# A change to a kernel

A Trainium2 kernel in Tile for eight cores. Each change is traced through the code before it is run; then its result is given, and at the end why.

## The inputs

From the reference program:

~~~python
kernel_name = 'mk_adj_resnorm_d2_adj_r2_90cfc2'
~~~

The reference program's inputs, by name, type and shape, before any split over the cores:

~~~text
x: bfloat16 [4096, 128]
adj: bfloat16 [4096, 4096]
L0_gnn_x2: bfloat16 [4096, 128]
L0_gnn_eps1: bfloat16 [1]
L0_gnn_eps2: bfloat16 [1]
L0_gnn_W1: bfloat16 [3, 128, 128]
L0_gnn_b1: bfloat16 [3, 128]
L0_gnn_W2: bfloat16 [3, 128, 128]
L0_gnn_b2: bfloat16 [3, 128]
L0_gnn_Wm: bfloat16 [128, 256]
L0_gnn_bm: bfloat16 [128]
L1_gnn_gcn_w: bfloat16 [128, 128]
L1_gnn_gcn_b: bfloat16 [128]
L1_gnn_ln_g: bfloat16 [128]
L1_gnn_ln_b: bfloat16 [128]
L1_gnn_w_in: bfloat16 [128, 512]
L1_gnn_conv_w: bfloat16 [256, 4]
L1_gnn_conv_b: bfloat16 [256]
L1_gnn_w_xp: bfloat16 [256, 40]
L1_gnn_w_dt: bfloat16 [8, 256]
L1_gnn_b_dt: bfloat16 [256]
L1_gnn_A_log: bfloat16 [256, 16]
L1_gnn_D_skip: bfloat16 [256]
L1_gnn_w_out: bfloat16 [256, 128]
~~~

## The kernel

This version passes the check below.

~~~python
from contextlib import ExitStack
import concourse.bass as bass
from concourse import mybir
from concourse.libnrt import ArmIdentity
from concourse.masks import make_identity
from concourse.replica_groups import get_dma_mask_from_physical
BF = mybir.dt.bfloat16
F32 = mybir.dt.float32
AF = mybir.ActivationFunctionType
ALU = mybir.AluOpType
GROUP = [list(range(8))]
N = 4096
KB = 32
NS = 2
W = 259
OD, EV = 2, 131
EPS = 1e-5
ARMS = {}
for _k in range(512):
    _a = ArmIdentity(_k, n=512)
    ARMS[(_a.node_id_4, _a.logical)] = _a.pa
def to_first(arm):
    rank = arm.logical % 8
    cores = [ARMS[(arm.node_id_4, arm.logical - rank + r)] for r in range(8)]
    return rank, cores[0], [get_dma_mask_from_physical(c.phys, cores[0].phys) for c in cores]
def input_shard_spec():
    return {}
def kernel(tc, ins, outs):
    nc = tc.nc
    out = outs[0]
    pid_s = nc.sync.partition_id()
    pid_v = nc.vector.partition_id()
    ET = mybir.EngineType
    with (
        tc.tile_pool(name="cst", bufs=1) as cst,
        tc.tile_pool(name="big", bufs=1) as big,
        tc.tile_pool(name="wk", bufs=2) as wk,
        tc.tile_pool(name="ps", bufs=1, space=bass.MemoryType.PSUM) as ps,
        ExitStack() as late,
        tc.manual_schedule(engines={ET.PE, ET.Activation, ET.DVE, ET.Pool, ET.SP}),
    ):
        early = ExitStack()
        st1 = early.enter_context(tc.tile_pool(name="st1", bufs=1))
        ps1 = early.enter_context(tc.tile_pool(name="ps1", bufs=1, space=bass.MemoryType.PSUM))
        def mm(o, l, r, st=True, sp=True):
            nc.tensor.matmul(o, l, r, start=st, stop=sp)
        nc.scalar.preload_act_table_set("natural_log_exp_and_others")
        adj = ins["adj"]
        adj_v = adj[:, :].rearrange("(b p two) k -> b two p k", p=128, two=2)
        adj_n = [st1.tile([128, N], BF, name="adjn", bufs=4) for _ in range(2 * NS)]
        def load_adj(i, pieces, which=None):
            w = N // pieces
            for c in which or range(pieces):
                nc.sync.dma_start(
                    out=adj_n[i][:, c * w:(c + 1) * w],
                    in_=adj_v[bass.ds(pid_s + (i // 2) * 8, 1), i % 2, :, c * w:(c + 1) * w].rearrange("u p k -> (u p) k"),
                )
        xk = st1.tile([128, 16, 2, 128], BF, name="xk")
        x2k = st1.tile([128, 16, 2, 128], BF, name="x2k")
        halo = st1.tile([6, N], BF, name="halo")
        def load_x(t, name):
            v = ins[name][:, :].rearrange("(b p two) f -> p b two f", p=128, two=2)
            for c in range(4):
                nc.sync.dma_start(out=t[:, 4 * c:4 * c + 4], in_=v[:, 4 * c:4 * c + 4])
        load_adj(0, 4)
        wrap = nc.sync.snap((pid_s * 256 + (N - 3)) % N)
        nc.sync.dma_start(out=halo[0:3, :], in_=adj[bass.ds(wrap, 3), :])
        nc.sync.dma_start(out=halo[3:6, :], in_=adj[bass.ds(pid_s * 256 + 2045, 3), :])
        load_x(xk, "x")
        load_adj(1, 4)
        load_x(x2k, "L0_gnn_x2")
        load_adj(2, 4, (0, 1))
        w_nat = cst.tile([128, 8, 128], BF, name="w_nat")
        for t, name in enumerate(("L0_gnn_W1", "L0_gnn_W2")):
            nc.sync.dma_start(out=w_nat[:, 3 * t:3 * t + 3, :], in_=ins[name][:, :, :].rearrange("l o f -> o l f"))
        nc.sync.dma_start(out=w_nat[:, 6:8, :], in_=ins["L0_gnn_Wm"][:, :].rearrange("o (t f) -> o t f", t=2))
        load_adj(2, 4, (2, 3))
        load_adj(3, 2)
        ident = cst.tile([128, 128], BF, name="ident")
        make_identity(nc, ident[:])
        gd = nc.gpsimd.dma_start
        bcol_b = cst.tile([128, 9], BF, name="bcol_b")
        for t, name in enumerate(("L0_gnn_eps1", "L0_gnn_eps2")):
            gd(out=bcol_b[:, 6 + t:7 + t], in_=ins[name][:].rearrange("(u o) -> u o", u=1).to_broadcast([128, 1]))
        for t, name in enumerate(("L0_gnn_b1", "L0_gnn_b2")):
            gd(out=bcol_b[:, 3 * t:3 * t + 3], in_=ins[name][:, :].rearrange("l o -> o l"))
        bm_b = cst.tile([128, 128], BF, name="bm_b")
        gd(out=bm_b[:], in_=ins["L0_gnn_bm"][:].rearrange("(u o) -> u o", u=1).to_broadcast([128, 128]))
        gd(out=bcol_b[:, 8:9], in_=ins["L1_gnn_gcn_b"][:].rearrange("(p o) -> p o", o=1))
        OFF_CB, OFF_DT = 0, 256
        brow = cst.tile([128, 512], BF, name="brow")
        nc.vector.memset(brow[:], 0.0)
        junk0 = ps.tile([128, 512], F32, name="junk0", tag="c", bufs=2)
        for _ in range(8):
            mm(junk0[:], brow[:, 0:128], brow[:])
        w_xp = cst.tile([128, 2, 40], BF, name="w_xp")
        gd(out=w_xp[:], in_=ins["L1_gnn_w_xp"][:, :].rearrange("(a p) k -> p a k", p=128))
        w_in = cst.tile([128, 512], BF, name="w_in")
        gd(out=w_in[:], in_=ins["L1_gnn_w_in"][:, :])
        cw_b = cst.tile([128, 2, 4], BF, name="cw_b")
        w_dt = cst.tile([8, 256], BF, name="w_dt")
        alog_b = cst.tile([128, 4], BF, name="alog_b")
        gcn_w = cst.tile([128, 128], BF, name="gcn_w")
        lng_b = cst.tile([128, 2], BF, name="lng_b")
        dsk_b = cst.tile([128, 2], BF, name="dsk_b")
        w_out = cst.tile([128, 2, 128], BF, name="w_out")
        nc.sync.dma_start(out=cw_b[:], in_=ins["L1_gnn_conv_w"][:, :].rearrange("(a p) k -> p a k", p=128))
        nc.sync.dma_start(out=w_dt[:], in_=ins["L1_gnn_w_dt"][:, :])
        alog_v = ins["L1_gnn_A_log"][:, :].rearrange("(a c h d) n -> c (d n) a h", a=2, c=8, h=2)
        for a in range(2):
            nc.sync.dma_start(out=alog_b[:, 2 * a:2 * a + 2], in_=alog_v[bass.ds(pid_s, 1), :, a, :].rearrange("u p h -> (u p) h"))
        for o, name in ((OFF_CB, "L1_gnn_conv_b"), (OFF_DT, "L1_gnn_b_dt")):
            nc.sync.dma_start(out=brow[0:1, o:o + 256], in_=ins[name][:].rearrange("(u o) -> u o", u=1))
        nc.sync.dma_start(out=gcn_w[:], in_=ins["L1_gnn_gcn_w"][:, :])
        for t, name in enumerate(("L1_gnn_ln_g", "L1_gnn_ln_b")):
            nc.sync.dma_start(out=lng_b[:, t:t + 1], in_=ins[name][:].rearrange("(p o) -> p o", o=1))
        nc.sync.dma_start(out=dsk_b[:], in_=ins["L1_gnn_D_skip"][:].rearrange("(a p) -> p a", p=128))
        nc.sync.dma_start(out=w_out[:], in_=ins["L1_gnn_w_out"][:, :].rearrange("(a p) o -> p a o", p=128))
        ones = cst.tile([128, 256], BF, name="ones")
        nc.vector.memset(ones[:], 1.0)
        mean_m = cst.tile([128, 128], BF, name="mean_m")
        nc.vector.memset(mean_m[:], 1.0 / 128)
        eighth = cst.tile([128, 128], BF, name="eighth")
        nc.vector.memset(eighth[:], 0.125)
        c40 = cst.tile([128, 1], F32, name="c40")
        nc.vector.memset(c40[:], 40.0)
        hmask = cst.tile([128, 8], F32, name="hmask")
        nc.vector.memset(hmask[:], 1.0)
        nc.vector.memset(hmask[:, 0:1], 0.0)
        SW = 4 + NS * 1024
        states = [cst.tile([128, SW], BF, name=f"state{q}") for q in range(4)]
        for q in range(4):
            nc.gpsimd.memset(states[q][:], 0.0)
        CW, BW = 516, 4098
        cb = cst.tile([128, 6 * CW + NS * BW], BF, name="cb")
        BO = [2 * CW, 4 * CW + BW]
        SL = [0, CW, 2 * CW + BW, 3 * CW + BW, 4 * CW + 2 * BW, 5 * CW + 2 * BW]
        CO = [[SL[i] for i in o] for o in ((1, 0, 2, 3), (4, 5, 3, 2))]
        bs = [cb[:, o:o + 2048].rearrange("p (r e m) -> p r e m", r=8, e=2) for o in BO]
        cs = [cb[:, o + 2048:o + 4096].rearrange("p (e r m) -> p e r m", e=2, r=8) for o in BO]
        for o in SL:
            nc.vector.memset(cb[:, o:o + 1], 0.0)
            nc.vector.memset(cb[:, o + 513:o + 514], 0.0)
        for j in range(NS):
            nc.vector.memset(cb[:, BO[j] + 4096:BO[j] + BW], 0.0)
        xs_dt = [cst.tile([128, 8, 128], BF, name=f"xsdt{j}") for j in range(NS)]
        for t in xs_dt:
            nc.vector.memset(t[64:128].rearrange("p r m -> p (r m)"), 0.0)
        xs_du = [cst.tile([32, 8, 256], BF, name=f"xsdu{j}") for j in range(NS)]
        hm = cst.tile([128, 1], F32, name="hm")
        cen_m = cst.tile([128, 128], BF, name="cen_m")
        w_t = cst.tile([128, 8, 128], BF, name="w_t")
        bcol = cst.tile([128, 9], F32, name="bcol")
        xb = cst.tile([128, NS, 2, 128], BF, name="xb")
        def setup_l0():
            nc.vector.tensor_copy(hm[:], hmask[:, bass.ds(pid_v, 1)])
            nc.vector.tensor_tensor(cen_m[:], ident[:], mean_m[:], ALU.subtract)
            pt = ps.tile([128, 8, 128], BF, name="pt", tag="c", bufs=2)
            for i in range(8):
                nc.tensor.transpose(pt[:, i, :], w_nat[:, i, :], ident[:])
            nc.scalar.copy(w_t[:], pt[:])
        def setup_cols():
            nc.vector.tensor_copy(bcol[:], bcol_b[:])
            nc.vector.tensor_scalar(bcol[:, 6:8], bcol[:, 6:8], 2.0, None, ALU.add)
        def setup_res():
            for j in range(NS):
                nc.vector.tensor_tensor(
                    xb[:, j], xk[:, bass.ds(pid_v + 8 * j, 1)].rearrange("p u two f -> p (u two) f"),
                    bm_b[:].unsqueeze(1).to_broadcast([128, 2, 128]), ALU.add)
        e0 = cst.tile([128, 4, 128], BF, name="e0")
        e1 = cst.tile([128, 4, 128], BF, name="e1")
        es = cst.tile([128, 4, 128], BF, name="es")
        sel8 = cst.tile([8, 128], BF, name="sel8")
        rsel = cst.tile([128, 2, 4, 128], BF, name="rsel")
        a_sc = cst.tile([128, 4], F32, name="a_sc")
        mrow = cst.tile([128, W], BF, name="mrow")
        nc.vector.memset(mrow[:], 0.0)
        lnb_m = cst.tile([128, W], BF, name="lnb_m")
        lng = cst.tile([128, 2], F32, name="lng")
        dsk = cst.tile([128, 2], F32, name="dsk")
        cw = cst.tile([128, 2, 4], F32, name="cw")
        diag = cst.tile([128, 4, 2, 128], BF, name="diag")
        w_k = cst.tile([128, 4, 2, 128], BF, name="w_k")
        xdt_t = cst.tile([8, 2, 128], BF, name="xdt_t")
        w_c = cst.tile([128, 2, 256], BF, name="w_c")
        w_bc = cst.tile([128, 2, 2, 128], BF, name="w_bc")
        def setup_bc():
            for t in range(2):
                for a in range(2):
                    nc.gpsimd.tensor_copy(
                        w_bc[:, a, t, :].rearrange("p (d n) -> p d n", n=16),
                        w_xp[:, a, 8 + 16 * t:24 + 16 * t].unsqueeze(1).to_broadcast([128, 8, 16]),
                    )
        def setup_sel():
            for t, e in ((0, e0), (1, e1)):
                nc.gpsimd.tensor_copy(
                    e[:].rearrange("p (a h) (d n) -> p a (h d) n", a=2, n=16),
                    ident[:, 0:64].rearrange("p (a e c) -> p e a c", a=2, e=2)[:, t].unsqueeze(3).to_broadcast([128, 2, 16, 16]),
                )
            nc.gpsimd.tensor_add(es[:], e0[:], e1[:])
            nc.gpsimd.tensor_copy(
                sel8[:].rearrange("p (d n) -> p d n", n=16), ident[0:8, 0:8].unsqueeze(2).to_broadcast([8, 8, 16]))
        def setup_diag():
            nc.gpsimd.tensor_copy(cw[:], cw_b[:])
            for k in range(4):
                for a in range(2):
                    nc.gpsimd.tensor_scalar(diag[:, k, a, :], ident[:], cw[:, a, k:k + 1], 0.0, ALU.mult, ALU.add)
        def setup_wk(k):
            pk = ps.tile([128, 2, 128], F32, name="pk", tag="c", bufs=2)
            for a in range(2):
                mm(pk[:, a, :], ones[:, 0:128], diag[:, k, a, :])
            nc.vector.tensor_tensor(w_k[:, k, :, :], pk[:], w_in[:, 0:256].rearrange("p (a c) -> p a c", a=2), ALU.mult)
        def setup_wc1():
            pt = ps.tile([8, 2, 128], BF, name="pt8", tag="c", bufs=2)
            for a in range(2):
                nc.tensor.transpose(pt[:, a, :], w_xp[:, a, 0:8], ident[:])
            nc.vector.tensor_copy(xdt_t[:], pt[:])
        def setup_wc2():
            pk = ps.tile([128, 2, 256], F32, name="pk2", tag="t", bufs=2)
            for a in range(2):
                mm(pk[:, a, :], xdt_t[:, a, :], w_dt[:])
            nc.vector.tensor_copy(w_c[:], pk[:])
        def setup_rsel(t):
            pt = ps.tile([128, 4, 128], BF, name="pt", tag="t", bufs=2)
            for q in range(4):
                nc.tensor.transpose(pt[:, q, :], (e0, e1)[t][:, q, :], ident[:])
            nc.vector.tensor_copy(rsel[:, t, :, :], pt[:])
        cen_g = cst.tile([128, 128], BF, name="cen_g")
        dg = wk.tile([128, 128], BF, name="dg", bufs=1)
        def setup_cen():
            pg = ps.tile([128, 128], F32, name="pg", tag="t", bufs=2)
            mm(pg[:], cen_m[:], dg[:])
            nc.vector.tensor_copy(cen_g[:], pg[:])
        w_outc = cst.tile([128, 2, 128], BF, name="w_outc")
        def setup_out():
            for a in range(2):
                st = wk.tile([128, 6], F32, name="st")
                nc.vector.bn_stats(st[:], w_out[:, a, :])
                mv = wk.tile([128, 1, 2], F32, name="mv")
                nc.vector.bn_aggr(mv[:, 0, :], st[:])
                nc.vector.tensor_scalar(w_outc[:, a, :], w_out[:, a, :], mv[:, 0, 0:1], None, ALU.subtract)
        def setup_a():
            nc.scalar.activation(a_sc[:], alog_b[:], AF.Exp)
            nc.vector.tensor_scalar(a_sc[:], a_sc[:], -1.0, None, ALU.mult)
            nc.vector.tensor_copy(lng[:], lng_b[:])
            nc.vector.tensor_copy(dsk[:], dsk_b[:])
            nc.vector.tensor_scalar(dg[:], ident[:], lng[:, 0:1], None, ALU.mult)
            for c0, c1 in ((0, OD), (EV - 1, EV)):
                nc.vector.tensor_scalar(mrow[0:1, c0:c1], hm[0:1, :].to_broadcast([1, c1 - c0]), 1e30, -1e30, ALU.mult, ALU.add)
            nc.vector.tensor_copy(lnb_m[:], lng_b[:, 1:2].to_broadcast([128, W]))
            nc.vector.tensor_scalar(lnb_m[:, 0:OD], lnb_m[:, 0:OD], hm[:], None, ALU.mult)
            nc.vector.tensor_scalar(lnb_m[:, EV - 1:EV], lnb_m[:, EV - 1:EV], hm[:], None, ALU.mult)
        adj_t = big.tile([128, KB, NS * W], BF, name="adj_t")
        x_new = cst.tile([128, NS, 2, 128], BF, name="x_new")
        x_all = big.tile([128, 16, 2, 128], BF, name="x_all")
        g_ps = [ps.tile([128, W], F32, name=f"g{j}", tag=f"g{j}") for j in range(NS)]
        axs = [ps1.tile([128, 2, 128], F32, name="ax", tag="ax", bufs=2) for i in range(4)]
        def layer_norm(srcs, dsts, on_act=0):
            n = len(srcs)
            mv = wk.tile([128, n, 2], F32, name="mv")
            for i, src in enumerate(srcs):
                st = wk.tile([128, 6], F32, name="st")
                nc.vector.bn_stats(st[:], src)
                nc.vector.bn_aggr(mv[:, i, :], st[:])
            yield
            lv = wk.tile([128, n, 1], F32, name="lv")
            nc.scalar.activation(lv[:], mv[:, :, 1:2], AF.Ln, bias=EPS)
            nc.scalar.activation(lv[:], lv[:], AF.Exp, scale=-0.5)
            yield
            for i in range(n - on_act, n):
                nb = wk.tile([128, 1], F32, name="nb")
                nc.vector.scalar_tensor_tensor(nb[:], mv[:, i, 0:1], -1.0, lv[:, i, :], ALU.mult, ALU.mult)
                nc.scalar.activation(dsts[i], srcs[i], AF.Identity, bias=nb[:], scale=lv[:, i, :])
            for i in range(n - on_act):
                nc.vector.tensor_scalar(dsts[i], srcs[i], mv[:, i, 0:1], lv[:, i, :], ALU.subtract, ALU.mult)
        def l1_products(i, j, r0=0, r1=8):
            for r in range(r0, r1):
                b, two = (i // 2) * 8 + r, i % 2
                mm(g_ps[j][:], x_all[:, b, two, :], adj_t[:, 2 * b + two, j * W:(j + 1) * W], i == 0 and r == 0, i == 3 and r == 7)
        def tcol(i):
            return (i // 2) * W + (EV, OD)[i % 2]
        def tr(i, b):
            pt = ps.tile([128, 8, 128], BF, name="pt", tag="t", bufs=2)
            for k in range(8):
                kb = b * 8 + k
                src = adj_n[i][:, (kb // 2) * 256:(kb // 2 + 1) * 256].rearrange("p (m two) -> p two m", two=2)[:, kb % 2, :]
                nc.tensor.transpose(pt[:, k, :], src, ident[:])
            dst = adj_t[:, b * 8:(b + 1) * 8, tcol(i):tcol(i) + 128]
            if b % 2 and i < 2:
                nc.scalar.copy(dst, pt[:])
            else:
                nc.vector.tensor_copy(dst, pt[:])
        def prod(i, g):
            t = g // 4
            for kb in range((g % 4) * 8, (g % 4) * 8 + 8):
                mm(axs[i][:, t, :], (xk, x2k)[t][:, kb // 2, kb % 2, :], adj_t[:, kb, tcol(i):tcol(i) + 128], kb == 0, kb == KB - 1)
        def l0_chain(i):
            j, two = i // 2, i % 2
            h2 = wk.tile([128, 2, 128], BF, name="h2")
            nc.vector.tensor_tensor(h2[:], axs[i][:], bcol[:, 6:8].unsqueeze(2).to_broadcast([128, 2, 128]), ALU.mult)
            hs = [h2[:, 0, :], h2[:, 1, :]]
            yield
            for l in range(3):
                for t in range(2):
                    pl = ps.tile([128, 128], F32, name="pl", tag="t" if i == 3 else "c", bufs=2)
                    mm(pl[:], w_t[:, 3 * t + l, :], hs[t])
                    h = wk.tile([128, 128], BF, name=f"h{t}", bufs=3)
                    if t == 0 or i < 3:
                        nc.scalar.activation(h[:], pl[:], AF.Relu, bias=bcol[:, 3 * t + l:3 * t + l + 1])
                    else:
                        nc.vector.tensor_scalar(h[:], pl[:], bcol[:, 3 * t + l:3 * t + l + 1], 0.0, ALU.add, ALU.max)
                    hs[t] = h[:]
                yield
            pl = ps.tile([128, 128], F32, name="pl", tag="t" if i == 3 else "c", bufs=2)
            mm(pl[:], ident[:], xb[:, j, two, :], True, False)
            for t in range(2):
                mm(pl[:], hs[t], w_t[:, 6 + t, :], False, t == 1)
            yield from layer_norm([pl[:]], [x_new[:, j, two, :]])
            dst = x_all[:, j * 8:(j + 1) * 8, two, :]
            with tc.collective(replica_groups=GROUP, shared_outs=[dst], sems=1) as cc:
                (sem,) = cc.sems
                inc = cc.remote_dma_broadcast_einops(dst, x_new[:, j, two, :], remote_sem=sem, repeat="R p f -> S p R f")
                cc.wait_inc(sem, inc, acquire=[dst])
            yield
        def halo_tr(pt, k0, k1):
            for kb in range(k0, k1):
                src = halo[:, (kb // 2) * 256:(kb // 2 + 1) * 256].rearrange("p (m two) -> p two m", two=2)[:, kb % 2, :]
                nc.tensor.transpose(pt[:, kb, :], src, ident[0:6, 0:6])
        def halo_cols(pt):
            for j in range(NS):
                nc.vector.tensor_copy(adj_t[:, :, j * W:j * W + 1], pt[:, :, 3 * j:3 * j + 1])
                nc.vector.tensor_copy(adj_t[:, :, j * W + 1:j * W + 2], pt[:, :, 3 * j + 2:3 * j + 3])
                nc.vector.tensor_copy(adj_t[:, :, j * W + EV - 1:j * W + EV], pt[:, :, 3 * j + 1:3 * j + 2])
        setup_sel()
        setup_bc()
        setup_diag()
        for b in range(4):
            tr(0, b)
        pth = ps.tile([128, KB, 6], BF, name="pth", tag="c", bufs=2)
        for g in range(4):
            halo_tr(pth, 8 * g, 8 * g + 8)
            prod(0, g)
        tr(1, 0)
        halo_cols(pth)
        tr(1, 1)
        prod(1, 0)
        tr(1, 2)
        prod(1, 1)
        tr(1, 3)
        prod(1, 2)
        prod(0, 4)
        prod(1, 3)
        for g in range(5, 8):
            prod(0, g)
        setup_cols()
        c0, c1, c2, c3 = (l0_chain(i) for i in range(4))
        next(c0)
        tr(2, 0)
        prod(1, 4)
        tr(2, 1)
        prod(1, 5)
        setup_l0()
        prod(1, 6)
        tr(2, 2)
        prod(1, 7)
        next(c0)
        next(c1)
        tr(2, 3)
        setup_res()
        prod(2, 0)
        next(c0)
        prod(2, 1)
        tr(3, 0)
        next(c0)
        prod(2, 2)
        tr(3, 1)
        next(c0)
        prod(2, 3)
        prod(2, 4)
        next(c0)
        prod(2, 5)
        next(c0)
        next(c1)
        tr(3, 2)
        prod(2, 6)
        next(c1)
        tr(3, 3)
        prod(2, 7)
        next(c2)
        next(c1)
        prod(3, 0)
        next(c1)
        prod(3, 1)
        next(c1)
        prod(3, 2)
        prod(3, 3)
        next(c1)
        next(c2)
        prod(3, 4)
        next(c2)
        prod(3, 5)
        next(c2)
        prod(3, 6)
        next(c2)
        prod(3, 7)
        next(c2)
        next(c3)
        next(c2)
        l1_products(0, 0, 0, 4)
        next(c3)
        l1_products(0, 0, 4, 8)
        next(c3)
        l1_products(0, 1, 0, 4)
        next(c3)
        l1_products(0, 1, 4, 8)
        next(c3)
        setup_wk(0)
        setup_wk(1)
        l1_products(1, 0, 0, 2)
        next(c3)
        l1_products(1, 0, 2, 8)
        next(c3)
        setup_wk(2)
        setup_wk(3)
        l1_products(2, 0, 0, 4)
        setup_wc1()
        l1_products(2, 0, 4, 8)
        setup_a()
        setup_wc2()
        l1_products(3, 0)
        early.close()
        sc = late.enter_context(tc.tile_pool(name="sc", bufs=2, reuse_waits="tile"))
        ps2 = late.enter_context(tc.tile_pool(name="ps2", bufs=1, space=bass.MemoryType.PSUM, reuse_waits="tile"))
        zg = cst.tile([128, NS, 2, 2, 128], BF, name="zg")
        skip = cst.tile([128, NS, 2, 2, 128], BF, name="skip")
        kept = {}
        def chain(j):
            def pst(shape, name, tag=None):
                return ps.tile(shape, F32, name=name, tag=tag or ("c", "t")[j], bufs=2)
            gt = wk.tile([128, W], BF, name="gt")
            nc.scalar.copy(gt[:], g_ps[j][:])
            yield
            ph = pst([128, W], "ph")
            if j == 0:
                mm(ph[:], ones[:, 0:128], mrow[:], True, False)
            mm(ph[:], gcn_w[:], gt[:], j == 1, True)
            hr = wk.tile([128, W], BF, name="hr")
            if j == 0:
                nc.scalar.activation(hr[:], ph[:], AF.Relu, bias=bcol[:, 8:9])
            else:
                nc.vector.tensor_scalar(hr[:], ph[:], bcol[:, 8:9], 0.0, ALU.add, ALU.max)
            yield
            pc = pst([128, W], "pc")
            mm(pc[:], cen_m[:], hr[:])
            sq = wk.tile([128, W], BF, name="sq")
            if j == 0:
                nc.scalar.activation(sq[:], pc[:], AF.Square)
                pc = pst([128, W], "pcg")
                mm(pc[:], cen_g[:], hr[:])
            else:
                pcs = wk.tile([128, W], BF, name="pcs", bufs=1)
                nc.vector.tensor_copy(pcs[:], pc[:])
                yield
                nc.vector.tensor_tensor(sq[:], pcs[:], pcs[:], ALU.mult)
                pc = pcs
            yield
            pv = pst([128, W], "pv")
            mm(pv[:], mean_m[:], sq[:])
            rs = wk.tile([128, W], F32, name="rsw")
            nc.scalar.activation(rs[:], pv[:], AF.Ln, bias=EPS)
            nc.scalar.activation(rs[:], rs[:], AF.Exp, scale=-0.5)
            yield
            hn = wk.tile([128, W], BF, name="hn")
            nc.vector.tensor_tensor(hn[:], pc[:], rs[:], ALU.mult)
            h = wk.tile([128, W], BF, name="hln")
            if j == 0:
                nc.vector.tensor_tensor(h[:], hn[:], lnb_m[:], ALU.add)
            else:
                nc.vector.tensor_scalar(h[:], hn[:], lng[:, 0:1], lng[:, 1:2], ALU.mult, ALU.add)
            yield
            taps = ((OD - 2, EV - 1, OD - 1, EV), (EV - 1, OD - 1, EV, OD))
            ev = wk.tile([128, 2, 256], F32, name="ev")
            u = wk.tile([128, 2, 2, 128], BF, name="u")
            uf = u[:].rearrange("p a e m -> p a (e m)")
            pxs = []
            for a in range(2):
                px = pst([128, 2, 128], "px")
                pxf = px[:].rearrange("p e m -> p (e m)")
                mm(pxf, brow[:, OFF_CB + a * 128:OFF_CB + (a + 1) * 128], ones[:, 0:256], True, False)
                for e in range(2):
                    for k in range(4):
                        mm(px[:, e, :], w_k[:, k, a, :], h[:, taps[e][k]:taps[e][k] + 128], False, e == 1 and k == 3)
                if j == 0:
                    nc.vector.tensor_scalar(ev[:, a, :], pxf, -40.0, None, ALU.max)
                pxs.append(pxf)
            yield
            def cap(a):
                if j:
                    nc.scalar.activation(ev[:, a, :], pxs[a], AF.Relu, bias=40.0)
            def exp1(a):
                nc.scalar.activation(ev[:, a, :], ev[:, a, :], AF.Exp, scale=-1.0, bias=40.0 if j else 0.0)
            def ln1(a):
                nc.scalar.activation(ev[:, a, :], ev[:, a, :], AF.Ln, bias=1.0)
            def sigm(a):
                nc.scalar.activation(ev[:, a, :], ev[:, a, :], AF.Exp, scale=-1.0)
            for f, a in (((cap, 0), (exp1, 0), (cap, 1), (ln1, 0), (exp1, 1), (sigm, 0), (ln1, 1), (sigm, 1)) if j else
                         ((exp1, 0), (ln1, 0), (exp1, 1), (sigm, 0), (ln1, 1), (sigm, 1))):
                f(a)
            for a in range(2):
                nc.vector.tensor_tensor(uf[:, a, :], pxs[a], ev[:, a, :], ALU.mult)
                if j == a:
                    pd = pst([128, 2, 256], "pd", "c")
                    for o in range(2):
                        mm(pd[:, o, :], brow[:, OFF_DT + o * 128:OFF_DT + (o + 1) * 128], ones[:, 0:256], o == 0, False)
                    if j == 0:
                        for o in range(2):
                            mm(pd[:, o, :], w_c[:, 0, o * 128:(o + 1) * 128], uf[:, 0, :], False, False)
                if j == 0 or a == 0:
                    yield
            yield
            for o, a in ((0, 1), (1, 1)) if j == 0 else ((0, 0), (1, 0), (0, 1), (1, 1)):
                mm(pd[:, o, :], w_c[:, a, o * 128:(o + 1) * 128], uf[:, a, :], False, a == 1 and o == 1)
            if j == 1:
                yield
            pbc = pst([128, 2, 256], "pbc", "c")
            for t in range(2):
                for a in range(2):
                    mm(pbc[:, t, :], w_bc[:, a, t, :], uf[:, a, :], a == 0, a == 1)
            bcb = wk.tile([128, 4, 128], BF, name="bcb")
            if j == 0:
                for t in range(2):
                    nc.vector.tensor_copy(bcb[:, 2 * t:2 * t + 2], pbc[:, t].rearrange("p (e m) -> p e m", e=2))
            yield
            av = wk.tile([128, 2, 256], F32, name="av")
            sdt = wk.tile([128, 2, 2, 128], BF, name="sdt")
            sdu = wk.tile([128, 2, 2, 128], BF, name="sdu")
            parts = [slice(0, 2)] if j else [slice(0, 1), slice(1, 2)]
            for p in parts:
                nc.scalar.activation(av[:, p], pd[:, p], AF.Abs)
            for p in parts:
                nc.scalar.activation(av[:, p], av[:, p], AF.Exp, scale=-1.0)
            if j:
                yield
            for p in parts:
                nc.scalar.activation(av[:, p], av[:, p], AF.Ln, bias=1.0)
            yield
            if j:
                nc.scalar.copy(bcb[:], pbc[:].rearrange("p t (e m) -> p (t e) m", e=2))
                yield
            for p in parts:
                nc.vector.scalar_tensor_tensor(sdt[:, p].rearrange("p a e m -> p a (e m)"), pd[:, p], 0.0, av[:, p], ALU.max, ALU.add)
            yield
            for p in parts:
                nc.vector.tensor_tensor(sdu[:, p], sdt[:, p], u[:, p], ALU.mult)
            kept[j] = (h, u, bcb, sdu, sdt)
            yield
        def exchange(j):
            dt_d, du_d = xs_dt[j][0:64, :, :], xs_du[j][:]
            b_d, c_d = bs[j], cs[j]
            with tc.collective(replica_groups=GROUP, shared_outs=[dt_d, du_d, b_d, c_d], sems=4) as cc:
                s0, s1, s2, s3 = cc.sems
                yield
                h, u, bcb, sdu, sdt = kept[j]
                def send_b():
                    return cc.remote_dma_broadcast_einops(b_d, bcb[:, 0:2, :], remote_sem=s2, repeat="R p g m -> S p R g m")
                def send_t():
                    return cc.remote_dma_broadcast_einops(
                        dt_d, sdt[:].rearrange("p a e m -> p (a e) m"), remote_sem=s0,
                        rearrange="R (S c) g m -> S (g c) R m", sizes=dict(S=8))
                def send_u():
                    return cc.remote_dma_broadcast_einops(
                        du_d, sdu[:].rearrange("p a e m -> p a (e m)"), remote_sem=s1,
                        rearrange="R (S c) a f -> S (a c) R f", sizes=dict(S=8))
                if j == 0:
                    inc_b, inc_t, inc_u = send_b(), send_t(), send_u()
                else:
                    inc_u, inc_t, inc_b = send_u(), send_t(), send_b()
                inc_c = cc.remote_dma_broadcast_einops(c_d, bcb[:, 2:4, :], remote_sem=s3, repeat="R p g m -> S p g R m")
                cc.wait_inc(s0, inc_t, acquire=[dt_d])
                cc.wait_inc(s1, inc_u, acquire=[du_d])
                cc.wait_inc(s2, inc_b, acquire=[b_d])
                cc.wait_inc(s3, inc_c, acquire=[c_d])
            yield
        skz = cst.tile([128, 2, 2, 128], BF, name="skz")
        gates = {}
        def gate_cb(j):
            pr = wk.tile([128, 128], BF, name="pr", bufs=1)
            bcb = kept[j][2]
            nc.gpsimd.tensor_tensor(pr[:], bcb[:, 0, :], bcb[:, 2, :], ALU.mult)
            yield
            pcb = ps.tile([128, 128], F32, name="pcb", tag="c", bufs=2)
            mm(pcb[:], eighth[:], pr[:])
            cbs = wk.tile([128, 128], F32, name=f"cbs{j}", bufs=1)
            if j:
                nc.scalar.copy(cbs[:], pcb[:])
            else:
                nc.vector.tensor_copy(cbs[:], pcb[:])
            gates["cb", j] = cbs
        def gate_tcb(j):
            tcb = wk.tile([128, 2, 128], BF, name="tcb", bufs=1)
            nc.gpsimd.tensor_tensor(
                tcb[:], kept[j][3][:, :, 0, :], gates["cb", j][:].unsqueeze(1).to_broadcast([128, 2, 128]), ALU.mult)
            gates["tcb", j] = tcb
        def gate_z(j):
            h, u, bcb, sdu, sdt = kept[j]
            pz = ps.tile([128, 2, 2, 128], F32, name="pz", tag="c", bufs=2)
            for a in range(2):
                for e in range(2):
                    mm(pz[:, a, e, :], w_in[:, 256 + a * 128:384 + a * 128], h[:, (EV, OD)[e]:(EV, OD)[e] + 128])
            pzf = pz[:].rearrange("p a e m -> p a (e m)")
            nc.scalar.copy(zg[:, j].rearrange("p a e m -> p a (e m)"), pzf)
            yield
            ez = wk.tile([128, 2, 256], F32, name="ez", tag="av")
            nc.scalar.activation(ez[:], pzf, AF.Relu, bias=40.0)
            yield
            nc.scalar.activation(ez[:], ez[:], AF.Exp, scale=-1.0, bias=40.0)
            yield
            nc.scalar.activation(ez[:], ez[:], AF.Ln, bias=1.0)
            yield
            sg = wk.tile([128, 2, 256], BF, name=f"sg{j}", bufs=1)
            nc.scalar.activation(sg[:], ez[:], AF.Exp, scale=-1.0)
            gates[j] = sg
            yield
        def gate_u(j):
            u = kept[j][1]
            for a in range(2):
                if j:
                    nc.scalar.mul(skip[:, j, a], u[:, a], dsk[:, a:a + 1])
                else:
                    nc.vector.tensor_scalar(skip[:, j, a], u[:, a], dsk[:, a:a + 1], None, ALU.mult)
        def gate_skip(j):
            (nc.vector if j else nc.gpsimd).tensor_tensor(
                skip[:, j, :, 0, :], skip[:, j, :, 0, :], gates["tcb", j][:], ALU.add)
        def gate_mul(eng, z, sg):
            eng.tensor_tensor(z, z, sg, ALU.mult)
        def by_row(j):
            return gates[j][:].rearrange("p a (e m) -> p a e m", e=2)
        def gate_skz():
            for e in range(2):
                nc.vector.tensor_tensor(skz[:, :, e, :], skip[:, 1, :, e, :], zg[:, 1, :, e, :], ALU.mult)
        steps = [(j, hf, q) for j in range(NS) for hf in range(2) for q in range(4)]
        NST = len(steps)
        live = {}
        def s_dma(s, n):
            j, hf, q = steps[s]
            r0 = 4 * hf
            ur = sc.tile([128, 2, 1024], BF, name="ur", bufs=2)
            for k in range(n):
                nc.sync.dma_start(
                    out=ur[:, k],
                    in_=xs_du[j][8 * (q + k):8 * (q + k) + 8, r0:r0 + 4, :].rearrange("p r f -> p (r f)").unsqueeze(1).to_broadcast([8, 16, 1024]))
                live[s + k] = dict(ur=ur)
        def s_exp(s, between=None):
            j, hf, q = steps[s]
            d = live[s]
            xf = xs_dt[j][:, 4 * hf:4 * hf + 4, :].rearrange("p r m -> p (r m)")
            pa = ps2.tile([128, 2, 512], F32, name="pa")
            mm(pa[:, 0, :], e0[:, q, :], xf)
            mm(pa[:, 1, :], e1[:, q, :], xf)
            if between:
                between()
            psm = ps.tile([128, 512], F32, name="psm", tag="g0")
            mm(psm[:], es[:, q, :], xf)
            d["a01"] = sc.tile([128, 2, 512], BF, name="a01", bufs=3)
            nc.scalar.activation(d["a01"][:], pa[:], AF.Exp, scale=a_sc[:, q:q + 1])
            d["ap"] = sc.tile([128, 512], F32, name="ap", bufs=3)
            nc.scalar.activation(d["ap"][:], psm[:], AF.Exp, scale=a_sc[:, q:q + 1])
        def s_bb(s, n=1):
            j, hf, q = steps[s]
            bbs = sc.tile([128, 2, 4, 2, 128], BF, name="bb", bufs=2)
            for k in range(n):
                live[s + k]["bb"] = bbs[:, k]
            b = bs[j][:, 4 * hf:4 * hf + 4]
            if s == 0:
                for e in range(2):
                    nc.vector.tensor_tensor(bbs[:, 0, :, e, :], live[0]["sel"][e], b[:, :, e, :], ALU.mult)
            else:
                nc.vector.tensor_tensor(
                    bbs[:, 0:n].rearrange("p k r e m -> p k (r e m)"), live[s]["ur"][:, 0:n],
                    b.rearrange("p r e m -> p (r e m)").unsqueeze(1).to_broadcast([128, n, 1024]), ALU.mult)
        def s_sel():
            live[0]["sel"] = []
            for e in range(2):
                o = ps.tile([128, 4, 128], F32, name="sel", tag="c", bufs=2)
                mm(o[:], sel8[:], xs_du[0][0:8, 0:4, e * 128:(e + 1) * 128])
                live[0]["sel"].append(o[:])
        def s_w(s):
            j, hf, q = steps[s]
            d = live[s]
            d["w"] = sc.tile([128, 512], BF, name="w", bufs=3)
            (nc.vector if s == 0 else nc.gpsimd).tensor_tensor(
                d["w"][:].rearrange("p (r m) -> p r m", r=4), d["bb"][:, :, 0, :],
                d["a01"][:, 1, :].rearrange("p (r m) -> p r m", r=4), ALU.mult)
        def s_cas(s):
            j, hf, q = steps[s]
            d = live[s]
            nc.gpsimd.tensor_tensor(
                cb[:, CO[j][q] + 1:CO[j][q] + 513], cs[j][:, 0, 4 * hf:4 * hf + 4, :].rearrange("p r m -> p (r m)"), d["a01"][:, 0, :], ALU.mult)
        def s_beta(s):
            d = live[s]
            d["pb"] = ps.tile([128, 512], F32, name="pb", tag="t", bufs=2)
            mm(d["pb"][:].rearrange("p (r m) -> p r m", r=4), ident[:], d["bb"][:, :, 1, :], True, False)
            mm(d["pb"][:], ident[:], d["w"][:], False, True)
        def s_scan(s):
            j, hf, q = steps[s]
            d = live[s]
            st = states[q]
            o = (2 * j + hf) * 512
            init = 0.0 if o == 0 else st[:, o + 1:o + 2]
            nc.vector.tensor_tensor_scan(st[:, o + 2:o + 514], d["ap"][:], d["pb"][:], init, ALU.mult, ALU.add)
        def s_y(s):
            j, hf, q = steps[s]
            d = live[s]
            st = states[q]
            o = (2 * j + hf) * 512
            d["y"] = sc.tile([128, 2, 514], BF, name="y")
            c_lo, c_hi = CO[j][q], BO[j] + 3072 + 512 * hf
            if s == NST - 2:
                nc.gpsimd.tensor_tensor(d["y"][:, 1, 0:256], cb[:, c_hi:c_hi + 256], st[:, o + 2:o + 258], ALU.mult)
                nc.vector.tensor_tensor(d["y"][:, 0, 0:514], cb[:, c_lo:c_lo + 514], st[:, o:o + 514], ALU.mult)
                nc.vector.tensor_tensor(d["y"][:, 1, 256:512], cb[:, c_hi + 256:c_hi + 512], st[:, o + 258:o + 514], ALU.mult)
                return
            for m0, m1 in ((0, 514),) if s < NST - 1 else ((0, 258), (258, 514)):
                ca = cb[:, c_lo + m0:c_lo + m1]
                sa = st[:, o + m0:o + m1]
                c = bass.AP(ca.tensor, ca.offset, [list(ca.ap[0]), [c_hi - c_lo, 2], [1, m1 - m0]])
                sv = bass.AP(sa.tensor, sa.offset, [list(sa.ap[0]), [2, 2], [1, m1 - m0]])
                nc.vector.tensor_tensor(d["y"][:, :, m0:m1], c, sv, ALU.mult)
        ys = {}
        def s_out(s, half=None):
            j, hf, q = steps[s]
            d = live[s]
            split = s >= NST - 4
            for h in range(2 if split else 1):
                if half not in (None, h):
                    continue
                if q == 0:
                    live["yp", h] = ps.tile([128, 512], F32, name="yp", tag=f"g{1 - h}")
                yp = live["yp", h]
                y = d["y"]
                m0, m1 = (256 * h, 256 * h + 256) if split else (0, 512)
                if s == NST - 2:
                    if h == 0:
                        for e, g in ((0, 0), (0, 1), (1, 1), (1, 0)):
                            mm(live["yp", g][:, 0:256], rsel[:, e, q, :], y[:, e, 256 * g + 1 - e:256 * g + 257 - e], False, False)
                    continue
                mm(yp[:, 0:m1 - m0], rsel[:, 1, q, :], y[:, 1, m0:m1], q == 0, False)
                mm(yp[:, 0:m1 - m0], rsel[:, 0, q, :], y[:, 0, m0 + 1:m1 + 1], False, q == 3)
                if q == 3:
                    if hf == 0:
                        ys[j] = sc.tile([64, 8, 128], BF, name="ys")
                    yd = ys[j][:, 4 * hf + m0 // 128:4 * hf + m1 // 128, :].rearrange("p r m -> p (r m)")
                    nc.scalar.copy(yd, yp[0:64, 0:m1 - m0])
        yrs, pos = {}, {}
        fas = [sc.tile([128, 8, 256], BF, name=f"fa{j}", bufs=1) for j in range(NS)]
        odd = sc.tile([128, NS, 128], BF, name="odd", bufs=1)
        def y_bcast(j, cc, sem):
            yr = yrs[j]
            inc = cc.remote_dma_broadcast_einops(
                yr[:], ys[j][:], remote_sem=sem, rearrange="R (g c) S m -> S (R c) g m", sizes=dict(g=4))
            cc.wait_inc(sem, inc, acquire=[yr[:]])
        def send_y(j):
            yrs[j] = sc.tile([128, 4, 128], BF, name="yr")
            with tc.collective(replica_groups=GROUP, shared_outs=[yrs[j][:]], sems=1) as cc:
                yield
                y_bcast(j, cc, cc.sems[0])
            yield
        def finale():
            yrs[1] = sc.tile([128, 4, 128], BF, name="yr")
            outs_ = [yrs[1][:]] + [t[:, 1:8, 0:128] for t in fas] + [t[:, :, 128:256] for t in fas]
            with tc.collective(replica_groups=GROUP, shared_outs=outs_, sems=2 * NS + 3) as cc:
                yield
                y_bcast(1, cc, cc.sems[2 * NS + 2])
                out_early(0)
                out_y(0)
                gate_skip(1)
                gate_mul(nc.vector, zg[:, 1, :, 1, :], by_row(1)[:, :, 1, :])
                gate_skz()
                out_early(1)
                out_y(1)
                out_norm(0)
                out_send(0, cc)
                out_store(0, cc)
                out_norm(1)
                out_send(1, cc)
                out_store(1, cc)
                out_done(cc)
                cc.wait_inc(
                    cc.sems[2 * NS + 1], NS * nc.gpsimd.remote_dma_broadcast_local_sem_inc,
                    acquire_for_writing=[odd[:]], block_collective=True)
            yield
        def out_early(j):
            pos[j] = [ps.tile([128, 128], F32, name=f"po{e}", tag="tc"[j], bufs=2)[:] for e in range(2)]
            for e in range(2):
                out_part(j, e)
        def out_part(j, e):
            mm(pos[j][e], ident[:], x_new[:, j, e, :], True, False)
            for a in range(2 if j else 0):
                mm(pos[j][e], skz[:, a, e, :], w_outc[:, a, :], False, False)
        def out_y(j):
            ygs = [sc.tile([128, 2, 128], BF, name=f"yg{e}") for e in range(2)]
            yr = yrs[j][:].rearrange("p (a e) m -> p a e m", e=2)
            if j == 0:
                for e in range(2):
                    nc.vector.tensor_tensor(ygs[e][:], yr[:, :, e, :], skip[:, j, :, e, :], ALU.add)
                gate_mul(nc.vector, zg[:, 0, :, 1, :], by_row(0)[:, :, 1, :])
            for e in range(2):
                nc.vector.tensor_tensor(ygs[e][:], ygs[e][:] if j == 0 else yr[:, :, e, :], zg[:, j, :, e, :], ALU.mult)
            for e in range(2):
                for a in range(2):
                    mm(pos[j][e], ygs[e][:, a, :], w_outc[:, a, :], False, a == 1)
        def out_norm(j):
            dsts = [fas[j][:, 0, 0:128], odd[:, j, :]]
            var = wk.tile([128, 2], F32, name="var")
            for e in range(2):
                nc.scalar.activation(dsts[e], pos[j][e], AF.Square, scale=128.0 ** -0.5, accum_out=var[:, e:e + 1])
            rstd = wk.tile([128, 2], F32, name="rstd")
            nc.scalar.activation(rstd[:], var[:], AF.Ln, bias=EPS)
            nc.scalar.activation(rstd[:], rstd[:], AF.Exp, scale=-0.5)
            nc.scalar.mul(dsts[0], pos[j][0], rstd[:, 0:1])
            nc.vector.tensor_scalar(dsts[1], pos[j][1], rstd[:, 1:2], None, ALU.mult)
        def out_send(j, cc):
            fa, sem = fas[j], cc.sems[j]
            for arm in tc.SwitchCoreId([ET.Pool]):
                rank, first, masks = to_first(arm)
                if rank:
                    cc.remote_dma(
                        fa[:, rank, 0:128], fa[:, 0, 0:128], remote_sem=sem,
                        pid=first.pnc, routing_id=first.rid, dma_engine_mask=masks[rank], local_sem=cc.sems[NS])
            inc = cc.remote_dma_broadcast_einops(
                fa[:, :, 128:256], odd[:, j, :], remote_sem=cc.sems[NS + 1 + j], repeat="R p f -> S p R f",
                local_sem=cc.sems[2 * NS + 1])
            cc.wait_inc(cc.sems[NS + 1 + j], inc, acquire=[fa[:, :, 128:256]])
        def out_store(j, cc):
            fa, sem = fas[j], cc.sems[j]
            for arm in tc.SwitchCoreId([ET.Pool, ET.SP]):
                rank, first, masks = to_first(arm)
                if rank == 0:
                    cc.wait_inc(sem, sum(m.bit_count() for m in masks[1:]), acquire=[fa[:, 1:8, 0:128]])
                    nc.sync.dma_start(
                        out=out[j * 2048:(j + 1) * 2048, :].rearrange("(r p two) f -> p r (two f)", p=128, two=2), in_=fa[:])
        def out_done(cc):
            for arm in tc.SwitchCoreId([ET.Pool]):
                rank, first, masks = to_first(arm)
                if rank:
                    cc.wait_inc(
                        cc.sems[NS], NS * masks[rank].bit_count(),
                        acquire_for_writing=[t[:, 0, 0:128] for t in fas], block_collective=True)
        c0, c1 = chain(0), chain(1)
        junk = ps2.tile([128, 2, 512], F32, name="junk", tag="pa")
        junks = [junk[:, 0, :]]
        def warm(n=1):
            for _ in range(n):
                mm(junks[-1], ident[:], adj_t[:, 0, 0:512])
        next(c0)
        setup_cen()
        l1_products(1, 1, 0, 2)
        next(c0)
        setup_out()
        l1_products(1, 1, 2, 7)
        next(c0)
        l1_products(1, 1, 7, 8)
        l1_products(2, 1, 0, 3)
        next(c0)
        l1_products(2, 1, 3, 8)
        l1_products(3, 1)
        next(c1)
        next(c0)
        next(c0)
        next(c1)
        setup_rsel(0)
        next(c1)
        warm(1)
        next(c0)
        next(c1)
        next(c0)
        setup_rsel(1)
        next(c1)
        next(c0)
        next(c0)
        next(c1)
        next(c0)
        next(c1)
        next(c0)
        next(c0)
        x0 = exchange(0)
        next(x0)
        next(x0)
        next(x0, None)
        cb0 = gate_cb(0)
        next(cb0)
        warm(3)
        next(cb0, None)
        gate_u(0)
        gate_tcb(0)
        gate_skip(0)
        next(c1)
        def bg_gen():
            yield from gate_z(0)
            next(cb1, None)
            yield from gate_z(1)
        bg = bg_gen()
        cb1 = gate_cb(1)
        junks.append(ps.tile([128, 512], F32, name="junk2", tag="g1")[:])
        s_dma(1, 1)
        s_dma(2, 2)
        live[0] = {}
        s_exp(0, s_sel)
        warm(2)
        s_exp(1)
        s_bb(0)
        s_w(0)
        s_cas(0)
        s_beta(0)
        next(c1)
        next(c1)
        s_bb(1)
        LAST = NST - 1
        for s in range(LAST):
            if s % 2 == 0 and s + 4 < NST:
                s_dma(s + 4, 2)
            if s == 1:
                next(c1)
            if s == 2:
                s_out(0)
                s_out(1)
            if s + 2 < NST:
                s_exp(s + 2)
            if s == 1:
                next(c1)
            if s == LAST - 2:
                s_out(s - 2)
            if 3 <= s <= 7 or (s > 8 and s % 4):
                next(bg, None)
            if s > 2 and s % 2 == 0:
                s_out(s - 2 if s < LAST - 1 else s - 1)
            if s == LAST - 3:
                s_bb(s + 2, 2)
            s_scan(s)
            if s == 2:
                next(c1)
            if s % 2 == 0 and s + 2 < LAST - 1:
                s_bb(s + 2, 2)
            if s == 2:
                next(c1)
            if s == LAST - 1:
                s_cas(LAST)
                s_scan(LAST)
                s_y(s)
            elif s % 2:
                s_y(s - 1)
                s_y(s)
            if s < LAST - 2:
                s_w(s + 1)
                s_cas(s + 1)
                s_beta(s + 1)
                if 2 < s < LAST - 3 and s % 2 == 0:
                    s_out(s - 1)
            elif s == LAST - 2:
                s_w(s + 1)
                s_beta(s + 1)
                s_w(LAST)
                s_cas(s + 1)
                junks.append(ps2.tile([128, 2, 512], F32, name="junk3", tag="pa")[:, 0, :])
                s_beta(LAST)
                s_out(s - 1)
            else:
                for _ in bg:
                    pass
                gate_u(1)
                gate_tcb(1)
                gate_mul(nc.gpsimd, zg[:, 1, :, 0, :], by_row(1)[:, :, 0, :])
                warm(4)
                s_out(s)
                s_y(LAST)
                s_out(LAST)
            if s == 0:
                next(c1)
                next(c1)
                x1 = exchange(1)
                next(x1)
            if s == 2:
                next(x1)
                next(x1, None)
            if s == 6:
                next(cb1)
            if s in (7, 12):
                open_y = finale() if s > 8 else send_y(0)
                next(open_y)
            if s == 8:
                gate_mul(nc.gpsimd, zg[:, 0, :, 0, :], by_row(0)[:, :, 0, :])
            if s == 9:
                next(open_y)
                next(open_y, None)
        next(open_y)
        next(open_y, None)
~~~

## The check

Each version is built for the chip and then run in the instruction-level simulator with its race detector on. The run must end, and the outputs must be finite and agree with the reference within bounds. A version can fail by a data race, a semaphore race, a deadlock, NaN or inf, wrong values, a read of memory that it has not written, or a refusal by the build. The simulator fills memory that was never written with NaN and refuses most reads of bytes that still belong to an earlier tile. Tile gives a tile its slot at its first write; tiles of one tag take their slots in the order in which the code first writes them, while other ready work may be reordered; a deadlock over slots is found when the kernel is built.

## Change 1, to the kernel above

~~~diff
--- before.py
+++ after.py
@@ -221,7 +221,7 @@
                 mm(pk[:, a, :], xdt_t[:, a, :], w_dt[:])
             nc.vector.tensor_copy(w_c[:], pk[:])
         def setup_rsel(t):
-            pt = ps.tile([128, 4, 128], BF, name="pt", tag="t", bufs=2)
+            pt = ps.tile([128, 4, 128], BF, name="pt", tag="tc"[t], bufs=2)
             for q in range(4):
                 nc.tensor.transpose(pt[:, q, :], (e0, e1)[t][:, q, :], ident[:])
             nc.vector.tensor_copy(rsel[:, t, :, :], pt[:])
@@ -874,7 +874,6 @@
         next(c0)
         next(c1)
         next(c0)
-        setup_rsel(1)
         next(c1)
         next(c0)
         next(c0)
@@ -889,7 +888,8 @@
         next(x0, None)
         cb0 = gate_cb(0)
         next(cb0)
-        warm(3)
+        setup_rsel(1)
+        warm(1)
         next(cb0, None)
         gate_u(0)
         gate_tcb(0)
~~~

### Trace

1. Hunk by hunk.
- Hunk 1: in `setup_rsel(t)` the PSUM tile `pt`, [128, 4, 128] BF, goes to tag `"tc"[t]`. So t=0 stays on "t" and t=1 moves to "c"; both tags have bufs=2 in pool `ps`.
- Hunk 2: the call `setup_rsel(1)` leaves its place between the eighth `next(c0)` and the fifth `next(c1)`.
- Hunk 3: `setup_rsel(1)` now follows `next(cb0)`, and `warm(3)` becomes `warm(1)`. It touches `e1`, `ident`, `rsel[:, 1]` and the "pa" tile `junk`.

2. Tile size. `pt` takes 4·128·2 = 1024 bytes per partition. Tag "c" already holds `junk0`, 512 F32 = 2048 bytes, so each slot is already a full bank and the pool does not grow. TensorE transposes write bf16 and DVE reads PSUM, which the Trainium skill's PSUM page allows.

3. Which "c" tiles are live at the new place? Chain 0 has 13 yields: gt, hr, sq, rs, h, px, uf0, uf1, one bare, pbc, Ln, sdt, sdu. The driver makes 13 `next(c0)` calls before `exchange(0)`. Its last "c" tiles are px0, px1, pd, pbc.
- px0 and px1 are last read by the two `uf` multiplies.
- `pbc` is last read by the two `bcb` copies at call 10.
- `pd` is last read by the `scalar_tensor_tensor` into `sdt` at call 12.
All these reads precede `setup_rsel(1)` in the code, so its slot release waits only on earlier work.

4. Does chain 1 hold a "c" tile there? Its calls before the exchange number 7, ending with px0 and px1, which use tag "t". Its `pd` takes "c" only at a==1, which is call 9. No chain 1 tile stands in "c" yet. "t", by contrast, is full with both px tiles, but t=1 does not ask for "t".

5. The "c" sequence onward is pd0, pbc0, rsel pt, pcb0, sel0, sel1, pd1, pbc1. Can the shift by one create a cycle?
- rsel pt needs pbc0 free (bcb, earlier).
- pcb0 needs pd0 free (sdt, earlier).
- sel0 needs rsel pt free: its DVE copy comes right after the transposes.
- sel1 needs pcb0 free: the `cbs` copy is emitted inside `next(cb0, None)`, before `s_exp(0, s_sel)`.
- pd1 and pbc1 need the sel tiles free: `s_bb(0)` reads both before calls 9 and 11.
Each wait points backward in every queue, so no slot cycle appears.

6. The "t" sequence with one tile less is pg, ph1, rsel0, pc1, pv1, px0, px1, pb0. px0 needs pc1, copied to `pcs`; px1 needs pv1, read by Ln. pb0, in `s_beta(0)`, needs px0, whose last read is uf0 at call 8; call 8 is emitted before `s_beta(0)`. px1 stays until call 9 while pb0 uses the other slot. This order holds.

7. Do PE or DVE wait on the gpsimd exchange through the new lines? PE runs four transposes of `e1`, written early by `setup_sel`, and DVE copies them. Neither operand comes from `xs_dt`, `xs_du` or the other shared buffers. After `warm(1)` PE reaches the `eighth` matmul, which waits for `pr` on gpsimd; `pr` reads `bcb`, a finished local tile. Pool does not need `rsel` to reach it.

8. Is `rsel[:, 1]` written before its first read? The first reader is `s_out(0)` at s == 2, in `mm(... rsel[:, 1, q, :] ...)`. The copy precedes the whole loop and goes by the same name, so the RAW dependency is tracked. Partial write is not at issue: q runs 0 to 3 over all 512 columns.

9. Accumulation bits. The PSUM page says a 2-byte PE transpose clears a bank's bits and overwrites. The next tile in that bank is sel0, written with start=True, so stale bits cannot add. `pd1` starts its bank at o == 0, and its o == 1 half then overwrites on cleared bits as its code needs. Transpose runs are 128 elements, even and aligned, so paired writes land correctly.

10. `warm(1)`: `junk` was first written by the earlier `warm(1)`, and nothing reads it. Two fewer dummy matmuls remove no wait that anything relies on; `s_exp(0)` takes "pa" after the last one.

11. Riskiest access: the transposes into the "c" slot that `pbc` of chain 0 leaves. It is closed by the `bcb` copies at call 10, ahead in DVE order. No fault was found, so the forecast is a clean run.

Verdict before the run: it passes the check (chance of passing: 94 in 100).

### Result

The version passed the check.

## Why change 1 passed

A near version deadlocked:

~~~text
concourse.bass_interp.DeadlockException: Deadlock detected!
Tile pt_1201 (needed by I-1202, InstMatmult from kernel.py::226) is waiting for a slot of tag 't' of pool 'ps' (bufs=2); all of that tag's slots are held by px_1165, px_1175.
Tile ur_1275 (needed by I-1276, InstDMACopy from kernel.py::649) is waiting for a slot of tag 'ur' (without tag= or offset=, a tile's tag is its name) of pool 'sc' (bufs=2); all of that tag's slots are held by ur_1227, ur_1229.
If the tiles on a line above must be live at the same time, raise bufs= for their tag or give some of them another tag.
[cut]
~~~

From that version to this one:

~~~diff
--- before.py
+++ after.py
@@ -222,5 +222,5 @@
             nc.vector.tensor_copy(w_c[:], pk[:])
         def setup_rsel(t):
-            pt = ps.tile([128, 4, 128], BF, name="pt", tag="t", bufs=2)
+            pt = ps.tile([128, 4, 128], BF, name="pt", tag="tc"[t], bufs=2)
             for q in range(4):
                 nc.tensor.transpose(pt[:, q, :], (e0, e1)[t][:, q, :], ident[:])
~~~

The riskiest point is the slot that the moved `setup_rsel(1)` asks for. By then `chain(1)` has run seven calls, so both "t" slots (`bufs=2`) hold its `px` tiles. Their last reads, `nc.vector.tensor_tensor(uf[:, a, :], pxs[a], ev[:, a, :], ALU.mult)`, come only in its calls eight and nine, after the moved line.

With `tag="t"`, as in the near version, `pt` needs a slot freed by later DVE work. The copy `nc.vector.tensor_copy(rsel[:, t, :, :], pt[:])` stands ahead of that work on DVE and needs the blocked transposes: a cycle. The message names it: `pt_1201` waits for "t", held by `px_1165` and `px_1175`. The `ur_1275` line is likely a consequence, since the readers of earlier `ur` tiles come later still.

`tag="tc"[t]` sends t=1 to "c". There `chain(0)` has left only `pd` and `pbc`, whose last reads, `sdt` and the `bcb` copies, stand earlier in the code. `rsel[:, 1]` is still written before `s_out(0)`, at s == 2.

The deciding rule, from the message and the code, is that a tile needs a slot whose holder's last access, read or write, does not come behind the new tile's own work. The near version gives no program; a simulator pass settles nothing about the chip.

The trace in hindsight. The forecast was right. Step 4 decided it: it found "t" full with both `px` tiles and saw that t=1 no longer asks for "t"; steps 3 and 5 closed the "c" side. Recounted: 13 `next(c0)` and seven `next(c1)` calls precede the exchange, `sdt` comes at call 12 of `chain(0)`, and `pd` of `chain(1)` at its call 9. The pass settles for the simulator the "c" order through `pbc1`, the accumulation bits in the reused bank and the drop to `warm(1)`. No step rested on left-out lines.

To carry over. When a block that takes a PSUM tile is moved later under `tc.manual_schedule`, list the tiles then holding its tag's slots and check that the last access, read or write, of a holder comes before the moved block in the code; otherwise the block can wait on work queued behind it.
